# A change to a kernel

A Trainium2 kernel in raw Bass. Each change is traced through the code before it is run; then its result is given, and at the end why.

## The reference

~~~python
import numpy as np
import jax
import jax.numpy as jnp
def _softmax(x, axis=-1):
    return jax.nn.softmax(x, axis=axis)
def _gelu(x):
    return jax.nn.gelu(x, approximate=True)
def _silu(x):
    return jax.nn.silu(x)
def _sigmoid(x):
    return jax.nn.sigmoid(x)
def _layernorm(x, axis=-1, eps=1e-05):
    m = jnp.mean(x, axis=axis, keepdims=True)
    v = jnp.var(x, axis=axis, keepdims=True)
    return (x - m) / jnp.sqrt(v + eps)
def _scatter_add(tgt, idx, src, axis=0):
    return tgt.at[idx].add(src)
def _segment_sum(src, seg, n):
    return jax.ops.segment_sum(src, seg, n)
kernel_name = 'mk_adj_preln_d2_adj_r2_f3b90c'
def setup_inputs(seed: int=0):
    np.random.seed(seed)
    _w = jnp.asarray
    def _rec_inputs():
        import jax
        import jax.numpy as jnp
        _gk = jax.random.key(seed)
        x = 0.0002141 + 1 * jax.random.normal(jax.random.fold_in(_gk, 1), (8192, 128), jnp.float32)
        _a = jax.random.bernoulli(jax.random.fold_in(_gk, 2), 0.000244141, (8192, 8192))
        _af = _a.astype(jnp.float32)
        adj = _af
        return (x, adj)
    x, adj = _rec_inputs()
    def _L0_gnn_setup():
        import jax, jax.numpy as jnp
        import numpy as np
        N = 3072
        IN_F = 128
        OUT_F = 128
        H = 4
        OUT_PER_HEAD = OUT_F // H
        ALPHA = 0.2
        NEG_BIG = -9000000000000000.0
        key = jax.random.key(seed)
        k1, k2, k3, k4 = jax.random.split(key, 4)
        h_mat = jax.random.normal(k1, (N, IN_F), dtype=jnp.float32)
        adj = (jax.random.uniform(k2, (N, N)) < 0.05).astype(jnp.float32)
        weight = jax.random.normal(k3, (IN_F, H * OUT_PER_HEAD), dtype=jnp.float32) * (1.0 / np.sqrt(IN_F))
        att_weight = jax.random.normal(k4, (H, 2 * OUT_PER_HEAD), dtype=jnp.float32) * (1.0 / np.sqrt(OUT_PER_HEAD))
        return {'h_mat': h_mat, 'adj': adj, 'weight': weight, 'att_weight': att_weight}
    _L0_gnn_all = _L0_gnn_setup()
    _L0_gnn_in = {k: v for k, v in _L0_gnn_all.items() if k in ('weight', 'att_weight')}
    del _L0_gnn_all
    def _L1_gnn_setup():
        import jax, jax.numpy as jnp
        import numpy as np
        N, DIM = (8192, 128)
        def _gru_cell(x, h, W_ih, W_hh, b_ih, b_hh):
            gi = x @ W_ih.T + b_ih
            gh = h @ W_hh.T + b_hh
            i_r, i_z, i_n = jnp.split(gi, 3, axis=-1)
            h_r, h_z, h_n = jnp.split(gh, 3, axis=-1)
            r = jax.nn.sigmoid(i_r + h_r)
            z = jax.nn.sigmoid(i_z + h_z)
            n = jnp.tanh(i_n + r * h_n)
            return (1.0 - z) * n + z * h
        key = jax.random.key(seed)
        ks = jax.random.split(key, 8)
        states = jax.random.normal(ks[0], (N, DIM), dtype=jnp.float32)
        adj = jax.random.uniform(ks[1], (N, N), dtype=jnp.float32)
        s = 1.0 / np.sqrt(DIM)
        W_msg = jax.random.uniform(ks[2], (DIM, DIM), minval=-s, maxval=s, dtype=jnp.float32)
        b_msg = jax.random.uniform(ks[3], (DIM,), minval=-s, maxval=s, dtype=jnp.float32)
        W_ih = jax.random.uniform(ks[4], (3 * DIM, DIM), minval=-s, maxval=s, dtype=jnp.float32)
        W_hh = jax.random.uniform(ks[5], (3 * DIM, DIM), minval=-s, maxval=s, dtype=jnp.float32)
        b_ih = jax.random.uniform(ks[6], (3 * DIM,), minval=-s, maxval=s, dtype=jnp.float32)
        b_hh = jax.random.uniform(ks[7], (3 * DIM,), minval=-s, maxval=s, dtype=jnp.float32)
        return {'states': states, 'adj': adj, 'W_msg': W_msg, 'b_msg': b_msg, 'W_ih': W_ih, 'W_hh': W_hh, 'b_ih': b_ih, 'b_hh': b_hh}
    _L1_gnn_all = _L1_gnn_setup()
    _L1_gnn_in = {k: v for k, v in _L1_gnn_all.items() if k in ('W_msg', 'b_msg', 'W_ih', 'W_hh', 'b_ih', 'b_hh')}
    del _L1_gnn_all
    return {'x': x, 'adj': adj, 'L0_gnn_weight': _L0_gnn_in['weight'], 'L0_gnn_att_weight': _L0_gnn_in['att_weight'], 'L1_gnn_W_msg': _L1_gnn_in['W_msg'], 'L1_gnn_b_msg': _L1_gnn_in['b_msg'], 'L1_gnn_W_ih': _L1_gnn_in['W_ih'], 'L1_gnn_W_hh': _L1_gnn_in['W_hh'], 'L1_gnn_b_ih': _L1_gnn_in['b_ih'], 'L1_gnn_b_hh': _L1_gnn_in['b_hh']}
def reference(x, adj, L0_gnn_weight, L0_gnn_att_weight, L1_gnn_W_msg, L1_gnn_b_msg, L1_gnn_W_ih, L1_gnn_W_hh, L1_gnn_b_ih, L1_gnn_b_hh):
    import jax
    import jax.numpy as jnp
    def _L0_gnn_ref(h_mat, adj, weight, att_weight):
        import jax, jax.numpy as jnp
        import numpy as np
        N = 3072
        IN_F = 128
        OUT_F = 128
        H = 4
        OUT_PER_HEAD = OUT_F // H
        ALPHA = 0.2
        NEG_BIG = -9000000000000000.0
        n = h_mat.shape[0]
        wh = jnp.matmul(h_mat, weight).reshape(n, H, OUT_PER_HEAD)
        a_src = att_weight[:, :OUT_PER_HEAD]
        a_dst = att_weight[:, OUT_PER_HEAD:]
        logit_parent = jnp.einsum('nhf,hf->nh', wh, a_src)
        logit_child = jnp.einsum('nhf,hf->nh', wh, a_dst)
        e = jax.nn.leaky_relu(logit_parent[:, None, :] + logit_child[None, :, :], ALPHA)
        att = jnp.where(adj[..., None] > 0, e, NEG_BIG)
        att = jax.nn.softmax(att, axis=1)
        h_prime = jnp.einsum('njh,jhf->nhf', att, wh)
        return h_prime.reshape(n, -1)
    def _L1_gnn_ref(states, adj, W_msg, b_msg, W_ih, W_hh, b_ih, b_hh):
        import jax, jax.numpy as jnp
        import numpy as np
        N, DIM = (8192, 128)
        def _gru_cell(x, h, W_ih, W_hh, b_ih, b_hh):
            gi = x @ W_ih.T + b_ih
            gh = h @ W_hh.T + b_hh
            i_r, i_z, i_n = jnp.split(gi, 3, axis=-1)
            h_r, h_z, h_n = jnp.split(gh, 3, axis=-1)
            r = jax.nn.sigmoid(i_r + h_r)
            z = jax.nn.sigmoid(i_z + h_z)
            n = jnp.tanh(i_n + r * h_n)
            return (1.0 - z) * n + z * h
        agg = adj @ states
        msg = jax.nn.relu(agg @ W_msg.T + b_msg)
        return _gru_cell(msg, states, W_ih, W_hh, b_ih, b_hh)
    h = jnp.maximum(_layernorm(x, axis=-1), 0.0)
    x = x + _L0_gnn_ref(h, adj, L0_gnn_weight, L0_gnn_att_weight)
    h = jnp.maximum(_layernorm(x, axis=-1), 0.0)
    x = x + _L1_gnn_ref(h, adj, L1_gnn_W_msg, L1_gnn_b_msg, L1_gnn_W_ih, L1_gnn_W_hh, L1_gnn_b_ih, L1_gnn_b_hh)
    return x
_drawn_inputs = setup_inputs
def setup_inputs(seed=0):
    import zlib
    import numpy as np
    out = dict(_drawn_inputs(seed))
    spreads = {}
    factors = {'L1_gnn_b_msg': 7.783, 'L1_gnn_b_ih': 3.167, 'L1_gnn_b_hh': 5.64}
    for name, (base, spread) in spreads.items():
        noise = np.random.default_rng([zlib.crc32(name.encode()), seed]).standard_normal(out[name].shape)
        drawn = base * np.exp(spread * noise) if base else spread * noise
        out[name] = jnp.asarray(drawn.astype(out[name].dtype))
    for name, factor in factors.items():
        out[name] = (out[name] * factor).astype(out[name].dtype)
    return out
~~~

## The kernel

This version passes the check below. Parts that the changes do not touch are left out, as marked.

~~~python
from contextlib import ExitStack
import numpy as np
import concourse.bass as bass
from concourse import mybir
F32 = mybir.dt.float32
BF16 = mybir.dt.bfloat16
I32 = mybir.dt.int32
ALU = mybir.AluOpType
ACT = mybir.ActivationFunctionType
AX = mybir.AxisListType
P = 128
N, D = 8192, 128
H = 4
F = D // H
T = N // P
G = 4
NG = T // G
ALPHA = 0.2
BIG = 9.0e15
EPS = 1e-5
SLOTS = 4
BITS = 14
IBITS = 10
WORDS = 592
HALF = WORDS // 2
LAST = N - (BITS - 1) * WORDS
CUT = (0, BITS // 2 * WORDS, N)
PIECE = CUT[1]
SEG = [(0, HALF // 2), (HALF // 2, HALF)]
CAND = 4 * 8
LEVELS = 3
K = 16
KR = K - 2
NEI0 = (127 + IBITS) * WORDS
W_DMAS = 4 + 2 * H + 9
TW = D + H
assert WORDS <= 1 << IBITS and BITS + IBITS <= 24 and WORDS == 2 * HALF and 0 < LAST <= WORDS
def gat_gru_kernel(nc, x, adj, weight, att, W_msg, b_msg, W_ih, W_hh, b_ih, b_hh, out):
    ctx = ExitStack()
    with ctx:
        def sb(name, shape, dt=F32):
            return ctx.enter_context(nc.sbuf_tensor(name, shape, dt))
        def sem(name):
            return ctx.enter_context(nc.semaphore(name))
        wh_table = nc.dram_tensor("wh_table", [N, TW], F32, kind="Internal").ap()
        g_table = nc.dram_tensor("g_table", [N, D], F32, kind="Internal").ap()
# ... lines 47 to 88 left out
        nbr = sb("nbr", [P, G, K])
        first2 = sb("first2", [P, G, 2])
# ... lines 91 to 97 left out
        edge_j = sb("edge_j", [P, G])
        idx = sb("idx", [P, G, 3], I32)
# ... lines 100 to 111 left out
        valid3 = sb("valid3", [P, 2, G, 3])
# ... lines 113 to 115 left out
        rows_in = sb("rows_in", [P, 2, G, 3, TW])
        vals_in = sb("vals_in", [P, 2, G, 3])
        mask = sb("mask", [P, G, 3])
        cm = sb("cm", [P, G, 3, H + 1])
# ... lines 120 to 154 left out
        def carve(k, n=1):
            return arena[:, k * G * D:(k + n) * G * D]
# ... lines 157 to 165 left out
        w_raw = ownT[:].rearrange("p a g e -> p (a g e)")[:, 0:7 * D].rearrange("p (c d) -> p c d", c=7)
        start = rows_in[0:96].rearrange("p a g k c -> p (a g k c)")
        b_raw = start[:, 0:6 * D]
        b_all = start[:, 6 * D:11 * D]
        b_part = start[:, 11 * D:16 * D]
        b_hi = start[:, 16 * D:19 * D].bitcast(BF16)[:, 0:5 * D]
        b_lo = start[:, 19 * D:22 * D].bitcast(BF16)[:, 0:5 * D]
        h_buf = rows_in[:, :, :, 0, 0:D]
        gen = adj_in[:, 2, :]
        adj_row = adj_in[:, 0:2, :].rearrange("p s c -> p (s c)")[:, 0:N]
# ... lines 176 to 194 left out
        ps = ctx.enter_context(nc.psum_tensor("ps", [P, 8, 512], F32))
# ... lines 196 to 298 left out
        def tiles(t0, n=G):
            return bass.ds(t0, n)
        def tile_of(a, t):
            return a[:, bass.ds(t, 1), :].rearrange("p o d -> p (o d)")
        def schedule(eng, body):
            body(0, 0, "c")
            body(1, 1, "ct")
            body(2, 0, "ctb")
            body(3, 1, "ctbg")
            with eng.Fori(2, NG // 2) as i:
                body(i * 2, 0, "ctbg")
                body(i * 2 + 1, 1, "ctbg")
            body(NG, 0, "tbg")
            body(NG + 1, 1, "bg")
            body(NG + 2, 0, "g")
        with nc.Block() as block:
# ... lines 315 to 330 left out
                def load(tile, half, slot):
                    a, b = CUT[half], CUT[half + 1]
                    sp.dma_start(adj_in[:, slot, 0:b - a], adj[bass.ds(tile * P, P), a:b]).then_inc(adj_sem[slot], 16)
                for n in range(SLOTS):
                    load(n // 2, n % 2, n)
                with sp.Fori(0, T // 2 - 1) as i:
                    for n in range(SLOTS):
                        sp.wait_ge(ind_done, i * SLOTS + n + 1)
                        load(i * 2 + 2 + n // 2, n % 2, n)
            @block.gpsimd
            def _(pool):
                nc.gpsimd.iota(iota_i[:], [[1, WORDS]], base=0, channel_multiplier=0)
                nc.gpsimd.iota(pid_i[:], [[0, 1]], base=0, channel_multiplier=1).then_inc(iota_done, 1)
                def gather(par, s):
                    pool.wait_ge(idx_done, s + 1)
                    pool.sem_inc(passed_pool, 1)
                    for t in range(G):
                        for k in range(3):
                            nc.gpsimd.indirect_dma_start(
                                out=rows_in[:, par, t, k, :], out_offset=None, in_=wh_table,
                                in_offset=bass.IndirectOffsetOnAxis(ap=idx[:, t, k:k + 1], axis=0),
                            ).then_inc(gathered[par], 16)
                            nc.gpsimd.indirect_dma_start(
                                out=vals_in[:, par, t, k:k + 1], out_offset=None, in_=adj_values,
                                in_offset=bass.IndirectOffsetOnAxis(ap=val_idx[:, t, k:k + 1], axis=0),
                            ).then_inc(gathered[par], 16)
                def store(q, par):
                    pool.wait_ge(table_rows, q + 1)
                    pool.dma_start(wh_rows[:, tiles(q * G), :], t_buf[:, par]).then_inc(table_out[par], 16)
                with pool.Fori(0, NG // 2) as i:
                    store(i * 2, 0)
                    store(i * 2 + 1, 1)
                for par in range(2):
                    pool.wait_ge(table_out[par], 16 * (NG // 2))
                gather(0, 0)
                gather(1, 1)
                with pool.Fori(1, NG // 2) as i:
                    for par in range(2):
                        pool.wait_ge(agg_mm, i * 2 + par - 1)
                        gather(par, i * 2 + par)
            @block.scalar
            def _(act):
                act.wait_ge(var_done, 1)
                nc.scalar.activation(sd0[:], var0[:], ACT.Sqrt, bias=epsc[:, 0:1]).then_inc(sd_done, 1)
                def relu0(q, par):
                    act.wait_ge(ln0_done, 1)
                    if not isinstance(q, int) or q >= 2:
                        act.wait_ge(htr_done, q - 1)
                    for t in range(G):
                        ins = nc.scalar.activation(h_buf[:, par, t, :], tile_of(x1, q * G + t),
                                                   ACT.Relu, bias=nmr0[:, tiles(q * G + t, 1)], scale=rs0[:, tiles(q * G + t, 1)])
                    ins.then_inc(h_done, 1)
                def turned0(q, par):
                    act.wait_ge(htr_done, q + 1)
                    if not isinstance(q, int) or q >= 2:
                        act.wait_ge(wh_done, q - 1)
                    nc.scalar.activation(hT[:, par].rearrange("p g d -> p (g d)"), ps[:, (7, 4)[par], :], ACT.Identity,
                                         accum_out=hsum[:, bass.ds(q, 1)]).then_inc(hT_done, 1)
                def ahead0(i):
                    relu0(i * 2 + 1, 1)
                    turned0(i * 2, 0)
                    relu0(i * 2 + 2, 0)
                    turned0(i * 2 + 1, 1)
                def indicate(s, t, half):
                    tile = s * G + t
                    slot = (2 * t + half) % SLOTS
                    if not isinstance(tile, int) or tile >= 2:
                        act.wait_ge(pack_done, tile - 1)
                    act.wait_ge(adj_sem[slot], (s * 2 + (2 * t + half) // SLOTS + 1) * 16)
                    a, b = CUT[half], CUT[half + 1]
                    nc.scalar.activation(ind[:, t % 2, a:b], adj_in[:, slot, 0:b - a].bitcast(I32), ACT.Relu, bias=1.0, scale=-1.0,
                                         accum_out=empty[:, bass.ds(tile * 2 + half, 1)]).then_inc(ind_done, 1)
# ... lines 403 to 413 left out
                def h2_rows(s):
                    act.wait_ge(ln2_done, s + 1)
                    for t in range(G):
                        ins = nc.scalar.activation(h2[:, t, :],
                                                   tile_of(x1, s * G + t),
                                                   ACT.Relu, bias=nmr1[:, tiles(s * G + t, 1)], scale=rs1[:, tiles(s * G + t, 1)])
                    ins.then_inc(h2_done, 1)
                def h2_columns(s):
                    act.wait_ge(h2tr_mm, s + 1)
                    nc.scalar.copy(hT[:, 0], ps_tr).then_inc(h2T_done, 1)
                def message_out(s, par):
                    act.wait_ge(g_mm, s + 1)
                    if not isinstance(s, int) or s >= 2:
                        act.wait_ge(g_out[par], (s - par) * 8)
                    nc.scalar.copy(g_buf[:, par, :, 0:D], ps_tr).then_inc(g_copied, 1)
                    act.wait_ge(g_copied, s + 1)
                    act.dma_start(g_rows[:, tiles(s * G), :], g_buf[:, par, :, 0:D]).then_inc(g_out[par], 16)
                def spread(s):
                    act.wait_ge(pm_done, s + 1)
                    nc.scalar.copy(pm3[:, :, 0, :], pm[:])
                    nc.scalar.copy(pm3[:, :, 1, :], pm[:])
                    act.wait_ge(pm_mm, s + 1)
                    nc.scalar.copy(pm3[:, :, 2, :], ps_pm).then_inc(pm3_done, 1)
                def received(s):
                    act.wait_ge(recv_mm, s + 1)
                    nc.scalar.copy(recv[:], ps_recv).then_inc(recv_done, 1)
                def exps(s):
                    act.wait_ge(lg_done, s + 1)
                    nc.scalar.activation(ex[:], lg[:], ACT.Exp).then_inc(ex_done, 1)
                def deviation(s):
                    act.wait_ge(var2_done, s + 1)
                    nc.scalar.activation(sd[:], mv[:, :, 1], ACT.Sqrt, bias=epsc[:, 0:1]).then_inc(sd2_done, 1)
# ... lines 446 to 477 left out
            def _(pe):
# ... lines 479 to 487 left out
                def turn0(q, par):
                    pe.wait_ge(h_done, q + 1)
                    if not isinstance(q, int) or q >= 2:
                        pe.wait_ge(hT_done, q - 1)
                    for t in range(G):
                        ins = nc.tensor.transpose(ps[:, (7, 4)[par], t * P:(t + 1) * P], h_buf[:, par, t, :], ident[:])
                    ins.then_inc(htr_done, 1)
                def project(q, par):
                    pe.wait_ge(hT_done, q + 1)
                    if not isinstance(q, int) or q >= 2:
                        pe.wait_ge(table_rows, q - 1)
                    for t in range(G):
                        ins = nc.tensor.matmul(ps[:, (5, 2)[par] + t // 2, (t % 2) * (TW + H):(t % 2 + 1) * (TW + H)], hT[:, par, t, :], wx[:],
                                               start=True, stop=True)
                    ins.then_inc(wh_done, 1)
                def ahead0(i):
                    turn0(i * 2 + 1, 1)
                    project(i * 2, 0)
                    turn0(i * 2 + 2, 0)
                    project(i * 2 + 1, 1)
# ... lines 508 to 517 left out
                def pack(s, t):
# ... lines 519 to 522 left out
                    for u in range(2):
                        o = ps[:, (t % 2) * 2 + u, 0:HALF]
                        nc.tensor.matmul(o, idx_w[:], idx_r[:, u * HALF:(u + 1) * HALF], start=True, stop=False)
                        for b in range(BITS):
                            c0 = b * WORDS + u * HALF
                            w = min(HALF, N - c0)
                            ins = nc.tensor.matmul(o[:, 0:w], bit_w[:, b, :], ind[:, t % 2, c0:c0 + w],
                                                   start=False, stop=(b == BITS - 1))
                    ins.then_inc(pack_done, 1)
                def rest_logits(s, par, busy):
                    pe.wait_ge(crest_done, s + 1)
                    if busy:
                        pe.wait_ge(recv_done, s + 2)
                    for t in range(G):
                        ins = nc.tensor.matmul(ps_c[:, t].rearrange("p k c -> p (k c)"), ownT[:, par, t, :],
                                               cm_rest[:, t].rearrange("p k c -> p (k c)"), start=True, stop=True)
                    ins.then_inc(c_mm, 1)
                def list_places(s, busy):
                    pe.wait_ge(rest_done, s + 1)
                    if busy:
                        pe.wait_ge(pm3_done, s - 1)
                    nc.tensor.matmul(ps_off, tri[:], rest[:], start=True, stop=True).then_inc(off_done, 1)
                def maxima(s, par):
                    pe.wait_ge(pm_done, s + 1)
                    for t in range(G):
                        ins = nc.tensor.matmul(ps_pm[:, t, :], own[:, par, t, :], pm[:, t, :], start=True, stop=True)
                    ins.then_inc(pm_mm, 1)
                def send_lists(s, par):
                    pe.wait_ge(own_done, s + 1)
                    for t in range(G):
                        ins = nc.tensor.matmul(ps_recv[:, t, :], own[:, par, t, :], send[:, t, :], start=True, stop=True)
                    ins.then_inc(recv_mm, 1)
                def aggregate(s, par):
                    pe.wait_ge(weighted, s + 1)
                    for t in range(G):
                        o = ps[:, 5 + t // 2, (t % 2) * TW:(t % 2 + 1) * TW]
                        nc.tensor.matmul(o, ident[:], rows_in[:, par, t, 0, :], start=True, stop=False)
                        nc.tensor.matmul(o, ident[:], rows_in[:, par, t, 1, :], start=False, stop=False)
                        ins = nc.tensor.matmul(o, ownT[:, par, t, :], rows_in[:, par, t, 2, :], start=False, stop=True)
                    ins.then_inc(agg_mm, 1)
                def message_columns(s):
                    pe.wait_ge(h2_done, s + 1)
                    if not isinstance(s, int) or s >= 1:
                        pe.wait_ge(g_copied, s)
                    for t in range(G):
                        ins = nc.tensor.transpose(ps_tr[:, t, :], h2[:, t, :], ident[:])
                    ins.then_inc(h2tr_mm, 1)
                def message_rows(s):
                    pe.wait_ge(h2T_done, s + 1)
                    for t in range(G):
                        ins = nc.tensor.matmul(ps_tr[:, t, :], hT[:, 0, t, :], wT[:, 0, :], start=True, stop=True)
                    ins.then_inc(g_mm, 1)
# ... lines 575 to 600 left out
            def _(dve):
                V = nc.vector
                steps = [0]
                def link(ins):
                    steps[0] += 1
                    ins.then_inc(dve_step, 1)
                    dve.wait_ge(dve_step, steps[0])
                def restart():
                    dve.sem_clear(dve_step)
                    steps[0] = 0
# ... lines 611 to 637 left out
                for b in range(BITS):
                    V.tensor_scalar(bit_w[:, b, :], ident[:], -float(1 << (b + IBITS)), None, ALU.mult)
                for t in range(G):
                    V.tensor_copy(send[:, t, K - 1:K], pid1[:])
                    V.tensor_scalar(tile_row[:, t:t + 1], pid[:], float(t * P), None, ALU.add)
                    ins = V.memset(tile_low[:, t:t + 1], float(t * P - 1))
                ins.then_inc(const_done, 1)
                dve.wait_ge(w_in, W_DMAS * 16)
# ... lines 646 to 649 left out
                link(V.tensor_copy(b_rows[:], b_hi[:]))
                link(V.tensor_tensor(b_part[:], b_all[:], b_hi[:], ALU.subtract))
                link(V.tensor_copy(b_lo[:], b_part[:]))
                link(V.tensor_copy(b_rows[32:64, :], b_lo[32:64, :]))
                link(V.tensor_tensor(b_part[:], b_part[:], b_lo[:], ALU.subtract))
                link(V.tensor_copy(b_rows[64:96, :], b_part[64:96, :]))
                dve.wait_ge(x_in, 16)
# ... lines 657 to 660 left out
                link(V.tensor_tensor(mean0[:], st0[:, :, 1], st0[:, :, 4], ALU.add))
                link(V.tensor_tensor(half0[:], st0[:, :, 1], st0[:, :, 4], ALU.subtract))
                link(V.tensor_tensor(var0[:], st0[:, :, 2], st0[:, :, 5], ALU.add))
                link(V.tensor_tensor(half0[:], half0[:], half0[:], ALU.mult))
# ... lines 665 to 678 left out
                def table(q, par):
                    dve.wait_ge(wh_done, q + 1)
                    if not isinstance(q, int):
                        dve.wait_ge(table_out[par], (q - par) * 8)
                    bank = (5, 2)[par]
                    v = ps[:, bank:bank + 2, 0:2 * (TW + H)].rearrange("p b (t c) -> p b t c", t=2)
                    V.tensor_copy(parent[:, tiles(q * G), :].rearrange("p (b t) h -> p b t h", b=2), v[:, :, :, TW:TW + H])
                    V.tensor_copy(child[:, tiles(q * G), :].rearrange("p (b t) h -> p b t h", b=2), v[:, :, :, D:TW])
                    V.tensor_copy(t_buf[:, par].rearrange("p (b t) c -> p b t c", b=2), v[:, :, :, 0:TW]) \
                        .then_inc(table_rows, 1)
                table(0, 0)
                table(1, 1)
                with dve.Fori(1, NG // 2) as i:
                    table(i * 2, 0)
                    table(i * 2 + 1, 1)
                dve.wait_ge(hT_done, NG)
                link(V.tensor_reduce(hbar[:], hsum[:], AX.X, ALU.add))
                V.tensor_scalar(hbar_b[:], hbar_b[:], hbar[:, 0:1], None, ALU.mult).then_inc(hbar_done, 1)
                dve.wait_ge(whbar_mm, 1)
                link(V.tensor_copy(whbar[:], ps[:, 5, 0:D]))
                restart()
                def search(s, t):
                    dve.wait_ge(pack_done, s * G + t + 1)
                    dve.sem_inc(passed_dve, 1)
                    for j in range(4):
                        a, b = SEG[j % 2]
                        ins = V.max(cand[:, t, j * 8:(j + 1) * 8], ps[:, (t % 2) * 2 + j // 2, a:b])
                    ins.then_inc(seg_done, 1)
                def decode(s):
                    dve.wait_ge(seg_done, s * G + G)
                    link(V.tensor_scalar(cand_i[:], cand[:], 0.0, None, ALU.max))
                    V.tensor_scalar(word_i[:], cand_i[:], (1 << IBITS) - 1, None, ALU.bitwise_and)
                    link(V.tensor_scalar(bits_i[:], cand_i[:], ((1 << BITS) - 1) << IBITS, None, ALU.bitwise_and))
                    link(V.tensor_copy(bits[:], bits_i[:]))
                    for n in range(LEVELS):
                        V.tensor_scalar(top[:].bitcast(I32), bits[:].bitcast(I32), 0x7F800000, None, ALU.bitwise_and)
                        link(V.tensor_scalar(expo[:], bits[:].bitcast(I32), 23, None, ALU.logical_shift_right))
                        V.scalar_tensor_tensor(out=taken[:, :, n * CAND:(n + 1) * CAND], in0=expo[:], scalar=float(WORDS),
                                               in1=word_i[:], op0=ALU.mult, op1=ALU.add)
                        link(V.tensor_tensor(bits[:], bits[:], top[:], ALU.subtract))
                    V.tensor_reduce(checks[:, 0, bass.ds(s, 1)], bits[:].rearrange("p g c -> p (g c)"), AX.X, ALU.max)
                    link(V.tensor_reduce(checks[:, 1, bass.ds(s, 1)], cand[:].rearrange("p g (s e) -> p (g s) e", e=8)[:, :, 7],
                                         AX.X, ALU.max))
                def list_neighbours(s, par):
                    for t in range(G):
                        ins = V.max(nbr[:, t, 0:8], taken[:, t, :])
                    link(ins)
                    for t in range(G):
                        ins = V.match_replace(out=taken2[:, t, :], in_to_replace=nbr[:, t, 0:8], in_values=taken[:, t, :], imm_value=0.0)
                    link(ins)
                    for t in range(G):
                        ins = V.max(nbr[:, t, 8:16], taken2[:, t, :])
                    link(ins)
                    V.tensor_scalar(valid[:, par], nbr[:], float(NEI0), None, ALU.is_ge)
                    V.tensor_scalar(send[:, :, 0:KR], nbr[:, :, 2:K], float(NEI0), 0.0, ALU.subtract, ALU.max)
                    link(V.tensor_scalar(first2[:], nbr[:, :, 0:2], float(NEI0), 0.0, ALU.subtract, ALU.max))
                    V.tensor_reduce(checks[:, 2, bass.ds(s, 1)], nbr[:, :, K - 1], AX.X, ALU.max)
                    V.tensor_reduce(rest[:], valid[:, par, :, 2:K], AX.X, ALU.add).then_inc(rest_done, 1)
                def list_edges(s, par):
                    dve.wait_ge(off_done, s + 1)
                    link(V.tensor_copy(send[:, :, KR], ps_off))
                    link(V.tensor_tensor(list_end[:], rest[:], send[:, :, KR], ALU.add))
                    V.tensor_reduce(checks[:, 3, bass.ds(s, 1)], list_end[:], AX.X, ALU.max)
                    for t in range(G):
                        V.tensor_scalar(below[:, t, :], iota[:], send[:, t, KR:KR + 1], None, ALU.is_lt)
                    link(V.memset(place[:], 0.0))
                    for t in range(G):
                        ins = V.scalar_tensor_tensor(out=own[:, par, t, :], in0=iota[:], scalar=list_end[:, t:t + 1],
                                                     in1=below[:, t, :], op0=ALU.is_lt, op1=ALU.subtract)
                    ins.then_inc(own_done, 1)
                def edge_indices(s, par):
                    dve.wait_ge(recv_done, s + 1)
                    V.tensor_scalar(valid3[:, par, :, 2], recv[:, :, K - 1], 0.0, None, ALU.is_gt)
                    V.tensor_copy(valid3[:, par, :, 0:2], valid[:, par, :, 0:2])
                    link(V.tensor_scalar(place[:], recv[:, :, KR], -1.0, pid[:, 0:1], ALU.mult, ALU.add))
                    link(V.tensor_tensor(sel[:, par], iota[:, 0:KR].unsqueeze(1).to_broadcast([P, G, KR]),
                                         place[:].unsqueeze(2).to_broadcast([P, G, KR]), ALU.is_equal))
                    link(V.tensor_tensor(picked[:], sel[:, par], recv[:, :, 0:KR], ALU.mult))
                    V.tensor_copy(idx[:, :, 0:2], first2[:])
                    V.tensor_copy(row_f[:, :, 0], tile_row[:])
                    V.tensor_copy(row_f[:, :, 1], tile_row[:])
                    link(V.tensor_reduce(edge_j[:], picked[:], AX.X, ALU.add))
                    V.tensor_copy(idx[:, :, 2], edge_j[:])
                    V.tensor_copy(edge_row[:, tiles(s * G)], recv[:, :, K - 1])
                    link(V.tensor_tensor(row_f[:, :, 2], recv[:, :, K - 1], tile_low[:], ALU.add))
                    link(V.tensor_scalar(row_f[:, :, 2], row_f[:, :, 2], 0.0, None, ALU.max))
                    V.tensor_copy(nbr_idx[:, tiles(s * G), :], idx[:])
                    V.tensor_scalar(tile_row[:], tile_row[:], float(G * P), None, ALU.add)
                    V.tensor_scalar(tile_low[:], tile_low[:], float(G * P), None, ALU.add)
                    link(V.tensor_copy(row_i[:], row_f[:]))
                    link(V.tensor_scalar(row_i[:], row_i[:], int(np.log2(N)), None, ALU.logical_shift_left))
                    V.tensor_tensor(val_idx[:], row_i[:], idx[:], ALU.bitwise_or).then_inc(idx_done, 1)
                    for t in range(G):
                        ins = V.tensor_scalar(ownT[:, par, t, :], iota1[:], recv[:, t, K - 1:K], None, ALU.is_equal)
                    link(ins)
                def child_logits(s, par):
                    dve.wait_ge(gathered[par], (s - par) * (3 * G * 2 * 8) + 3 * G * 2 * 16)
                    link(V.tensor_tensor(nbr_val[:, tiles(s * G), :], vals_in[:, par], valid3[:, par], ALU.mult))
                    link(V.tensor_scalar(mask[:], nbr_val[:, tiles(s * G), :], 0.0, None, ALU.is_gt))
                    V.tensor_tensor(cm[:, :, :, 0:H], rows_in[:, par, :, :, D:TW],
                                    mask[:].unsqueeze(3).to_broadcast([P, G, 3, H]), ALU.mult)
                    link(V.tensor_copy(cm[:, :, :, H], mask[:]))
                    V.tensor_tensor(cm_rest[:], sel[:, par].unsqueeze(3).to_broadcast([P, G, KR, H + 1]),
                                    cm[:, :, 2, :].unsqueeze(2).to_broadcast([P, G, KR, H + 1]), ALU.mult) \
                        .then_inc(crest_done, 1)
                def row_maximum(s, par):
# ... lines 785 to 791 left out
                    V.tensor_copy(pm[:, :, 0:H], parent[:, tiles(s * G), :])
                    link(V.tensor_reduce(cmax[:], logit_c[:].rearrange("p g k h -> p g h k"), AX.X, ALU.max))
                    link(V.tensor_tensor(smax[:], cmax[:], pm[:, :, 0:H], ALU.add))
                    V.scalar_tensor_tensor(out=pm[:, :, H:2 * H], in0=smax[:], scalar=ALPHA, in1=smax[:],
                                           op0=ALU.mult, op1=ALU.max).then_inc(pm_done, 1)
                def edge_logits(s, par):
                    dve.wait_ge(pm3_done, s + 1)
                    lgv = lg[:].rearrange("p (g k) h -> p g k h", g=G)
                    link(V.tensor_tensor(lgv, rows_in[:, par, :, :, D:TW], pm3[:, :, :, 0:H], ALU.add))
                    link(V.scalar_tensor_tensor(out=lg2[:], in0=lg[:], scalar=ALPHA, in1=lg[:], op0=ALU.mult, op1=ALU.max))
                    link(V.tensor_tensor(lgv, lg2[:].rearrange("p (g k) h -> p g k h", g=G), pm3[:, :, :, H:2 * H], ALU.subtract))
                    V.tensor_scalar(lg[:], lg[:], 0.0, None, ALU.min).then_inc(lg_done, 1)
                def weigh(s, par):
                    dve.wait_ge(ex_done, s + 1)
                    r = rows_in[:, par].rearrange("p g k c -> p (g k) c")
                    link(V.tensor_tensor(r[:, :, D:TW], ex[:],
                                         mask[:].rearrange("p g k -> p (g k)").unsqueeze(2).to_broadcast([P, 3 * G, H]), ALU.mult))
                    rf = r[:, :, 0:D].rearrange("p e (h f) -> p e h f", h=H)
                    V.tensor_tensor(rf, rf, r[:, :, D:TW].unsqueeze(3).to_broadcast([P, 3 * G, H, F]), ALU.mult) \
                        .then_inc(weighted, 1)
                def add_first(s):
                    dve.wait_ge(agg_mm, s + 1)
                    agg = ps[:, 5:7, 0:2 * TW].rearrange("p b (t c) -> p b t c", t=2)
                    link(V.tensor_scalar(zsafe[:].rearrange("p (b t) h -> p b t h", b=2), agg[:, :, :, D:TW], 0.5, None, ALU.max))
                    V.tensor_scalar(none[:].rearrange("p (b t) -> p b t", b=2), agg[:, :, :, D], 0.5, None, ALU.is_lt)
                    link(V.reciprocal(rz[:], zsafe[:]))
# ... lines 818 to 833 left out
                def finish_norm(s):
                    dve.wait_ge(sd2_done, s + 1)
                    link(V.reciprocal(rs1[:, tiles(s * G)], sd[:]))
                    V.scalar_tensor_tensor(out=nmr1[:, tiles(s * G)], in0=mv[:, :, 0], scalar=-1.0, in1=rs1[:, tiles(s * G)], op0=ALU.mult, op1=ALU.mult) \
                        .then_inc(ln2_done, 1)
# ... lines 839 to 868 left out
                schedule(dve, body)
                V.tensor_reduce(over[:, 4:5], empty[:], AX.X, ALU.max)
                link(V.tensor_reduce(over[:, 0:4], checks[:], AX.X, ALU.max))
                for n, bound in enumerate((0.5, float(1 << IBITS), float(NEI0), P + 0.5, PIECE + 0.5)):
                    ins = V.tensor_scalar(over[:, 5 + n:6 + n], over[:, n:n + 1], bound, None, ALU.is_ge)
                link(ins)
                V.tensor_reduce(over1[:], over[:, 5:10], AX.X, ALU.max).then_inc(over_done, 1)
                dve.wait_ge(over_mm, 1)
                link(V.tensor_reduce(over_f[:], ps[0:1, 0, 0:P], AX.X, ALU.max))
                link(V.tensor_copy(over_i[:], over_f[:]))
                restart()
        with nc.Block() as block:
# ... lines 881 to 900 left out
                            sp.wait_ge(fin_done, i * 2 + par + 1)
                            sp.dma_start(out_rows[:, tiles((i * 2 + par) * G), :], fin[:, par]).then_inc(out_done[par], 16)
                    for par in range(2):
                        sp.wait_ge(out_done[par], 16 * (NG // 2))
            @block.gpsimd
            def _(pool):
                general = pool.value_load(over_i[0:1, 0:1], min_val=0, max_val=1)
                with pool.If(general > 0):
                    pool.sem_inc(passed_pool, 1)
                with pool.Else():
                    def gather(q, par):
                        pool.wait_ge(idx2_done, q + 1)
                        pool.sem_inc(passed_pool, 1)
                        for t in range(G):
                            for k in range(3):
                                nc.gpsimd.indirect_dma_start(
                                    out=rows_in[:, par, t, k, 0:D], out_offset=None, in_=g_table,
                                    in_offset=bass.IndirectOffsetOnAxis(ap=idx2[:, par, t, k:k + 1], axis=0),
                                ).then_inc(gathered2[par], 16)
                    for par in range(2):
                        pool.wait_ge(g_out[par], 16 * (NG // 2))
                    gather(0, 0)
                    gather(1, 1)
                    with pool.Fori(1, NG // 2) as i:
                        for par in range(2):
                            pool.wait_ge(agg2_mm, i * 2 + par - 1)
                            gather(i * 2 + par, par)
            @block.vector
            def _(dve):
                V = nc.vector
                steps = [0]
                def link(ins):
                    steps[0] += 1
                    ins.then_inc(dve_step, 1)
                    dve.wait_ge(dve_step, steps[0])
                def restart():
                    dve.sem_clear(dve_step)
                    steps[0] = 0
                def column(a, i):
                    return a[:, bass.ds(i, 1), :].rearrange("p o h -> p (o h)")
                def stage(b):
                    V.tensor_copy(gen_block, adj_row[:, bass.ds(b * P, P)]).then_inc(block_done, 1)
                general = dve.value_load(over_i[0:1, 0:1], min_val=0, max_val=1)
                with dve.If(general > 0):
                    dve.sem_inc(gen_tile, 1)
                    dve.sem_inc(gen_store_free, 1)
                    with dve.Fori(0, T) as i:
# ... lines 948 to 952 left out
                        with dve.Fori(0, T) as b:
# ... lines 954 to 957 left out
                            for h in range(H):
                                ins = V.scalar_tensor_tensor(out=gen_max[:, h, :], in0=gen_pen, scalar=child[:, bass.ds(b, 1), h],
                                                             in1=gen_max[:, h, :], op0=ALU.add, op1=ALU.max)
                            link(ins)
                            restart()
                        V.memset(over[:], 0.0).then_inc(max_step, 1)
                        dve.wait_ge(max_mm, i + 1)
                        link(V.tensor_reduce(cmax[:, 0, :], ps[:, 1, :].rearrange("p (h j) -> p h j", h=H), AX.X, ALU.max))
                        V.tensor_copy(pm[:, 0, 0:H], column(parent, i))
                        link(V.tensor_tensor(smax[:, 0, :], cmax[:, 0, :], column(parent, i), ALU.add))
                        link(V.scalar_tensor_tensor(out=pm[:, 0, H:2 * H], in0=smax[:, 0, :], scalar=ALPHA, in1=smax[:, 0, :],
                                                    op0=ALU.mult, op1=ALU.max))
                        link(V.tensor_scalar(gen_cols, pm[:, 0, :].unsqueeze(2).to_broadcast([P, 2 * H, P]), 1.0, None, ALU.mult))
                        V.memset(over[:], 0.0).then_inc(cols_done, 1)
# ... lines 972 to 975 left out
                        with dve.Fori(0, T) as b:
# ... lines 977 to 981 left out
                            link(ins)
                            link(V.scalar_tensor_tensor(out=gen_lg, in0=gen_lg, scalar=ALPHA, in1=gen_lg, op0=ALU.mult, op1=ALU.max))
                            link(V.tensor_tensor(gen_lg, gen_lg, gen_pm[:, H:2 * H, :], ALU.subtract))
                            V.tensor_scalar(gen_lg, gen_lg, 0.0, None, ALU.min).then_inc(gen_lg_done, 1)
                            dve.wait_ge(gen_ex_done, i * T + b + 1)
# ... lines 987 to 990 left out
                            restart()
                        link(V.tensor_scalar(zsafe[:, 0, :], gen_acc[:, D:TW], 0.5, None, ALU.max))
                        V.tensor_scalar(none[:, 0:1], gen_acc[:, D:D + 1], 0.5, None, ALU.is_lt)
                        link(V.reciprocal(rz[:, 0, :], zsafe[:, 0, :]))
# ... lines 995 to 1006 left out
                    with dve.Fori(0, T) as i:
# ... lines 1008 to 1024 left out
                        dve.wait_ge(gen_n_done, i + 1)
                        link(V.tensor_tensor(gen_u, gen_h, gen_n, ALU.subtract))
                        V.tensor_tensor(gen_pen, gen_n, tile_of(x1, i), ALU.add)
                        link(V.scalar_tensor_tensor(out=gen_u, in0=gen_rz[:, D:2 * D], scalar=1.0, in1=gen_u, op0=ALU.add, op1=ALU.mult))
# ... lines 1029 to 1035 left out
                with dve.Else():
                    def indices(q, par):
                        V.tensor_copy(idx2[:, par], nbr_idx[:, tiles(q * G), :]).then_inc(idx2_done, 1)
                    def prepare(q, par):
                        dve.wait_ge(gathered2[par], (q - par) * (3 * G * 8) + 3 * G * 16)
                        for t in range(G):
                            V.tensor_scalar(ownT[:, par, t, :], iota1[:], edge_row[:, tiles(q * G + t, 1)], None, ALU.is_equal)
                        r = rows_in[:, par].rearrange("p g k c -> p (g k) c")[:, :, 0:D]
                        V.tensor_tensor(r, r, nbr_val[:, tiles(q * G), :].rearrange("p g k -> p (g k)").unsqueeze(2)
                                        .to_broadcast([P, 3 * G, D]), ALU.mult).then_inc(weighted2, 1)
                    def gates(q, par):
                        i_n, h_n = ps[:, 0:G, 2 * D:3 * D], ps[:, 0:G, 3 * D:4 * D]
                        dve.wait_ge(rz_done, q + 1)
                        V.scalar_tensor_tensor(out=rh[:], in0=rzt[:, :, 0:D], scalar=1.0, in1=h_n, op0=ALU.add, op1=ALU.mult) \
                            .then_inc(dve_step, 1)
                        dve.wait_ge(dve_step, q * 4 + 1)
                        V.scalar_tensor_tensor(out=rh[:], in0=rh[:], scalar=0.5, in1=i_n, op0=ALU.mult, op1=ALU.add) \
                            .then_inc(rh_done, 1)
                    def finish(q, par):
                        dve.wait_ge(n_done, q + 1)
                        V.tensor_tensor(rh[:], h2r[:, par], nt[:], ALU.subtract).then_inc(dve_step, 1)
                        V.tensor_tensor(nt[:], nt[:], x1[:, tiles(q * G), :], ALU.add)
                        dve.wait_ge(dve_step, q * 4 + 2)
# ... lines 1059 to 1069 left out
                    def body(q, par, more, idx_more):
                        if idx_more:
                            indices(q + 2, par)
                        if more:
                            prepare(q + 1, 1 - par)
                        gates(q, par)
                        finish(q, par)
                    body(0, 0, True, True)
                    body(1, 1, True, True)
                    with dve.Fori(1, NG // 2 - 1) as i:
                        body(i * 2, 0, True, True)
                        body(i * 2 + 1, 1, True, True)
                    body(NG - 2, 0, True, False)
                    body(NG - 1, 1, False, False)
            @block.scalar
            def _(act):
# ... lines 1086 to 1117 left out
                with act.Else():
                    def normed(q, par):
                        if not isinstance(q, int) or q >= 2:
                            act.wait_ge(fin_done, q - 1)
                        for t in range(G):
                            ins = nc.scalar.activation(h2r[:, par, t, :], tile_of(x1, q * G + t), ACT.Relu,
                                                       bias=nmr1[:, tiles(q * G + t, 1)], scale=rs1[:, tiles(q * G + t, 1)])
                        ins.then_inc(h2r_done, 1)
# ... lines 1126 to 1144 left out
                    body(NG - 2, 0)
                    body(NG - 1, 1, False)
            @block.tensor
            def _(pe):
                general = pe.value_load(over_i[0:1, 0:1], min_val=0, max_val=1)
                def turn(n):
                    pe.wait_ge(block_done, n + 1)
                    nc.tensor.transpose(ps[:, 0, 0:P], gen_block, ident[:]).then_inc(turned, 1)
                with pe.If(general > 0):
# ... lines 1154 to 1180 left out
                    with pe.Fori(0, T) as i:
# ... lines 1182 to 1197 left out
                        nc.tensor.matmul(o[:, 0:3 * D], gen_rows[:, 1, :], wT[:, 1:4, :].rearrange("p c d -> p (c d)"),
                                         start=False, stop=True).then_inc(gen_gates, 1)
                with pe.Else():
                    def body(q, par):
# ... lines 1202 to 1232 left out
_INS = ['x', 'adj', 'L0_gnn_weight', 'L0_gnn_att_weight', 'L1_gnn_W_msg', 'L1_gnn_b_msg', 'L1_gnn_W_ih', 'L1_gnn_W_hh',
        'L1_gnn_b_ih', 'L1_gnn_b_hh']
def kernel(**inputs):
# ... lines 1236 to 1241 left out
    for name in _INS:
        a = _np.ascontiguousarray(inputs[name])
        arrays[f"in_{name}"] = a
        args[name] = nc.dram_tensor(f"in_{name}", a.shape, _mybir.dt.from_np(a.dtype), kind="ExternalInput").ap()
    out = nc.dram_tensor("out_0", (N, D), F32, kind="ExternalOutput").ap()
# ... lines 1247 to 1252 left out
~~~

## The check

Each version is built for the chip and then run in the instruction-level simulator with its race detector on. The run must end, and the outputs must be finite and agree with the reference within bounds. A version can fail by a data race, a semaphore race, a deadlock, NaN or inf, wrong values, a read of memory that it has not written, or a refusal by the build. The simulator fills memory that was never written with NaN and refuses most reads of bytes that still belong to an earlier tile.

## Change 1, to the kernel above

~~~diff
--- before.py
+++ after.py
@@ -349,10 +349,12 @@
                             nc.gpsimd.indirect_dma_start(
                                 out=rows_in[:, par, t, k, :], out_offset=None, in_=wh_table,
                                 in_offset=bass.IndirectOffsetOnAxis(ap=idx[:, t, k:k + 1], axis=0),
+                                bounds_check=N - 1, oob_is_err=False,
                             ).then_inc(gathered[par], 16)
                             nc.gpsimd.indirect_dma_start(
                                 out=vals_in[:, par, t, k:k + 1], out_offset=None, in_=adj_values,
                                 in_offset=bass.IndirectOffsetOnAxis(ap=val_idx[:, t, k:k + 1], axis=0),
+                                bounds_check=N * N - 1, oob_is_err=False,
                             ).then_inc(gathered[par], 16)
                 def store(q, par):
                     pool.wait_ge(table_rows, q + 1)
@@ -696,6 +698,8 @@
                 V.tensor_scalar(hbar_b[:], hbar_b[:], hbar[:, 0:1], None, ALU.mult).then_inc(hbar_done, 1)
                 dve.wait_ge(whbar_mm, 1)
                 link(V.tensor_copy(whbar[:], ps[:, 5, 0:D]))
+                link(V.memset(rows_in[:], 0.0))
+                link(V.memset(vals_in[:], 0.0))
                 restart()
                 def search(s, t):
                     dve.wait_ge(pack_done, s * G + t + 1)
@@ -731,7 +735,7 @@
                     link(ins)
                     V.tensor_scalar(valid[:, par], nbr[:], float(NEI0), None, ALU.is_ge)
                     V.tensor_scalar(send[:, :, 0:KR], nbr[:, :, 2:K], float(NEI0), 0.0, ALU.subtract, ALU.max)
-                    link(V.tensor_scalar(first2[:], nbr[:, :, 0:2], float(NEI0), 0.0, ALU.subtract, ALU.max))
+                    link(V.tensor_scalar(first2[:], nbr[:, :, 0:2], float(NEI0), None, ALU.subtract))
                     V.tensor_reduce(checks[:, 2, bass.ds(s, 1)], nbr[:, :, K - 1], AX.X, ALU.max)
                     V.tensor_reduce(rest[:], valid[:, par, :, 2:K], AX.X, ALU.add).then_inc(rest_done, 1)
                 def list_edges(s, par):
@@ -758,7 +762,7 @@
                     V.tensor_copy(row_f[:, :, 0], tile_row[:])
                     V.tensor_copy(row_f[:, :, 1], tile_row[:])
                     link(V.tensor_reduce(edge_j[:], picked[:], AX.X, ALU.add))
-                    V.tensor_copy(idx[:, :, 2], edge_j[:])
+                    V.scalar_tensor_tensor(out=idx[:, :, 2], in0=valid3[:, par, :, 2], scalar=-1.0, in1=edge_j[:], op0=ALU.add, op1=ALU.add)
                     V.tensor_copy(edge_row[:, tiles(s * G)], recv[:, :, K - 1])
                     link(V.tensor_tensor(row_f[:, :, 2], recv[:, :, K - 1], tile_low[:], ALU.add))
                     link(V.tensor_scalar(row_f[:, :, 2], row_f[:, :, 2], 0.0, None, ALU.max))
@@ -916,6 +920,7 @@
                                 nc.gpsimd.indirect_dma_start(
                                     out=rows_in[:, par, t, k, 0:D], out_offset=None, in_=g_table,
                                     in_offset=bass.IndirectOffsetOnAxis(ap=idx2[:, par, t, k:k + 1], axis=0),
+                                    bounds_check=N - 1, oob_is_err=False,
                                 ).then_inc(gathered2[par], 16)
                     for par in range(2):
                         pool.wait_ge(g_out[par], 16 * (NG // 2))
~~~

### Trace

1. The hunks in order.
 - Pool `gather` in the first block: both indirect DMAs gain `bounds_check` (N-1, N*N-1) with `oob_is_err=False`. Touches `rows_in`, `vals_in`, `gathered[par]`.
 - DVE after `whbar`: linked memsets of `rows_in` and `vals_in` to 0.0, before `restart()`.
 - `list_neighbours`: `first2` loses its clamp at 0.
 - `edge_indices`: `idx[:, :, 2]` becomes `valid3 - 1 + edge_j`.
 - Second-block gather: `bounds_check=N - 1` into `rows_in[..., 0:D]`, with `gathered2[par]`.

2. Which indices result? WORDS is 592 and `NEI0 = (127+10)*592 = 81104`. `taken = expo*592 + word_i`. A candidate with a bit left has bits at least 1<<10, so expo >= 137 and taken >= 81104. An exhausted candidate has expo 0 and taken = `word_i` in 0..1023. `first2` is therefore a neighbour number, or between -81104 and -80081. These are exact in fp32, and the copy to I32 `idx` keeps the sign. No invalid slot can look like a row in 0..8191.

3. Third index: is an unused edge slot -1? `valid3[..., 2] = recv[K-1] > 0`. Without an owner column, the `own` matmul gives recv all zero, so `picked = sel * 0`, `edge_j = 0`, result -1. With an owner, 1 - 1 + edge_j = edge_j. `valid3` is written at the top of `edge_indices`, and several linked DVE instructions, including the `edge_j` reduction, stand before the new read. The operands are SBUF slices of shape [P, G]; two tensor inputs and an immediate fit VectorE, and all start at partition 0. This closes.

4. Value index: `row_i << 13`, then `bitwise_or` with `idx`. The valid case is row*8192 + j, at most 67108863 = N*N-1. With a negative idx the sign bit survives the OR, so `val_idx` is negative; with -1 it is -1. The third `row_f` is still clamped at 0. The OR is raw-bit, which the Trainium skill says is exact.

5. Are negative indices rejected? Taken as unsigned they exceed the bound; taken as signed they lie below zero. The check is stated only as an upper bound in the call, and the Trainium skill does not say how a negative index compares. No printed line contradicts a skip. It remains the residual uncertainty.

6. Skipped rows keep old bytes: are those ever unwritten? Both memsets cover all of [P,2,G,3,TW] and [P,2,G,3]. `gather(0,0)` waits `idx_done >= 1`, which DVE raises after both linked memsets. So every byte is written before `child_logits` reads it.

7. Do the memsets race with older users of `rows_in`? `h_buf` is written by ACT `relu0` and read by PE `turn0`. DVE waits `hT_done >= NG` (16); `turned0(15)` waits `htr_done >= 16`, after `turn0(15)` waited `h_done >= 16`. Bias scratch in `start` was loaded under `w_in` and consumed by linked DVE copies. `vals_in` has no printed earlier user. Closed by `dve.wait_ge(hT_done, NG)`.

8. Reuse: `gather(0, 2)` waits `agg_mm >= 1`, so `aggregate(0)` has read parity 0; weighted rows remain in skipped slots. For s=2, `nbr_val = vals_in * valid3` makes a stale adjacency value 0, so `mask` is 0 and `cm` is 0. `edge_logits` adds a stale weight, finite, to pm3; `min 0` precedes Exp. `weigh` multiplies ex by mask 0, then the stale row by 0. The last trip, s=15, behaves the same on parity 1. Lines of `row_maximum` and `add_first` are partly left out; the printed inputs to them hold zeros in the masked slots.

9. Semaphores: 24 DMAs per step still chain 16 each, and `child_logits` waits (s-par)*192 + 384: 384 for s=0, 768 for s=2. No call or increment was removed; a skipped element is not a missing DMA.

10. Second block: `idx2` copies `nbr_idx`, whose negatives are skipped again. The first D columns then hold finite weighted rows from the first block or earlier second-block products. `prepare` multiplies by `nbr_val`, 0 in just those slots. The declaration of `nbr_idx` is left out. `agg2_mm` ordering is unaltered.

11. Links: the two extra `link` calls precede `restart()`, which clears `dve_step` after its last wait was met, so later counts start from 0 as before.

12. No race, stale NaN or wrong product was found. The riskiest new access is the read of a skipped slot in `child_logits`, closed by the memset before `idx_done` and by the `valid3` product. The forecast is a pass, with the handling of negative indices as the doubt.

Verdict before the run: it passes the check (chance of passing: 73 in 100).

### Result

The version passed the check. It also gave the right result on a Trainium2 chip.

## Why change 1 passed

A near version produced NaN or inf:

~~~text
NonfiniteError: vals_in has 515 nan elements, 33.52864583333333%
~~~

From that version to this one:

~~~diff
--- before.py
+++ after.py
@@ -699,4 +699,6 @@
                 dve.wait_ge(whbar_mm, 1)
                 link(V.tensor_copy(whbar[:], ps[:, 5, 0:D]))
+                link(V.memset(rows_in[:], 0.0))
+                link(V.memset(vals_in[:], 0.0))
                 restart()
                 def search(s, t):
~~~

The risk is a skipped gather slot. `first2` is no longer clamped and `idx[:, :, 2]` becomes -1 without an owner, so unused slots carry negative indices. With `oob_is_err=False` the gather leaves their bytes alone. `child_logits` still reads all of `vals_in[:, par]`.

The rule, from the code and the check: a slot the gather may skip needs a finite value first, because multiplying by a zero in `valid3` does not remove NaN. `link(V.memset(vals_in[:], 0.0))` supplies it, and the `rows_in` memset does the same for rows. Both cover both parities and finish before DVE raises `idx_done`, on which `gather` waits.

The near version lacks only these two lines. Its message names `vals_in`: 515 is 33.53% of 1536, which is P·G·3, one parity's slice. That fits the `vals_in[:, par]` operand of `child_logits`, likely at its first use; the message does not name the instruction. A fault on unwritten `rows_in` bytes alone is not run.

Before the change, the clamp at 0 and `edge_j` of 0 kept unused indices in range, so every slot was filled. On later trips, skipped slots hold older finite data, which `valid3` and `mask` turn to zero.

The trace in hindsight. Step 6 decided it: both memsets complete before `idx_done`, so every byte is written before `child_logits` reads it. Step 8 covers reuse of a parity.

Recounted: 81104, -81104 to -80081, 67108863, 24 DMAs, 384 and 768 all hold.

Step 5 left open how a negative index compares with the bound; the near version's NaN shows that the simulator skips such slots, and the chip's right result agrees. Step 9's "a skipped element is not a missing DMA" was a guess; the completed run bears it out. Steps 7, 8 and 10 touch left-out lines: earlier users of `vals_in`, parts of `row_maximum` and `add_first`, and the declaration of `nbr_idx`.

To carry over. When a change lets an indirect gather skip out-of-range indices, check that every destination slot, in each buffer parity, is given a finite value before its first read, since a later multiply by a zero mask does not remove NaN.
